# A change to a kernel

A Trainium2 kernel in raw Bass. Each change is traced through the code before it is run; then its result is given, and at the end why.

## The inputs

From the reference program:

~~~python
kernel_name = 'mk_prb_d2_jaxref_r4_91a37f'
~~~

The reference program's inputs, by name, type and shape:

~~~text
L0_attn_x: float32 [1, 4096, 256]
L0_attn_Wq: float32 [1024, 256]
L0_attn_Wk: float32 [1024, 256]
L0_attn_Wv: float32 [1024, 256]
L0_attn_Wo: float32 [256, 1024]
L0_attn_Wg: float32 [16, 256]
L0_attn_Wb: float32 [16, 256]
L0_attn_cq_w: float32 [1024, 1, 4]
L0_attn_cq_b: float32 [1024]
L0_attn_ck_w: float32 [1024, 1, 4]
L0_attn_ck_b: float32 [1024]
L0_attn_cv_w: float32 [1024, 1, 4]
L0_attn_cv_b: float32 [1024]
L0_ffn_router_w: float32 [16, 256]
L0_ffn_router_bias: float32 [16]
L0_ffn_up_proj: float32 [16, 256, 128]
L0_ffn_gate_proj: float32 [16, 256, 128]
L0_ffn_down_proj: float32 [16, 128, 256]
L0_ffn_sh_gate: float32 [256, 256]
L0_ffn_sh_up: float32 [256, 256]
L0_ffn_sh_down: float32 [256, 256]
L1_attn_Wq: float32 [256, 256]
L1_attn_bq: float32 [256]
L1_attn_Wk: float32 [256, 256]
L1_attn_bk: float32 [256]
L1_attn_Wv: float32 [256, 256]
L1_attn_bv: float32 [256]
L1_attn_Wo: float32 [256, 256]
L1_attn_bo: float32 [256]
L1_ffn_router_prob: float32 [4, 512, 4]
L1_ffn_norm_w: float32 [256]
L1_ffn_norm_b: float32 [256]
L1_ffn_q_w: float32 [256, 256]
L1_ffn_q_b: float32 [256]
L1_ffn_k_w: float32 [256, 256]
L1_ffn_k_b: float32 [256]
L1_ffn_v_w: float32 [256, 256]
L1_ffn_v_b: float32 [256]
L1_ffn_o_w: float32 [256, 256]
L1_ffn_o_b: float32 [256]
~~~

## The kernel

This version passes the check below. Parts that the changes do not touch are left out, as marked.

~~~python
from contextlib import ExitStack
import numpy as np
import concourse.bass as bass
from concourse import mybir
F32 = mybir.dt.float32
F16 = mybir.dt.float16
U32 = mybir.dt.uint32
ALU = mybir.AluOpType
ACT = mybir.ActivationFunctionType
AX = mybir.AxisListType
P = 128
T = 4096
D = 256
KC = D // P
NT = T // P
BLK = 512
NB = T // BLK
H0, KD = 16, 64
NPAIR = H0 * KD // P
C = 64
NCH = T // C
CPB = BLK // C
# ... lines 23 to 28 left out
HF = 8
DF = D // HF
# ... lines 31 to 35 left out
def shape_constants():
# ... lines 37 to 61 left out
    at = 0
    for name, a in parts.items():
        CONST_COLS[name] = (at, at + a.shape[1])
        at += a.shape[1]
    return np.ascontiguousarray(np.concatenate(list(parts.values()), 1).astype(np.float32))
# ... lines 67 to 71 left out
def wait_apart(eng, g, *waits):
    values = [eng.to_reg(value) for _, value in waits]
    eng.wait_ge(g.const_in, 16)
    for (sem, _), value in zip(waits, values):
        eng.wait_ge(sem, value)
def phase_norm_router(nc, g, ctx):
    def sb(name, shape, dt=F32):
        return ctx.enter_context(nc.sbuf_tensor(name, shape, dt))
    def ps(name, shape):
        return ctx.enter_context(nc.psum_tensor(name, shape, F32))
    sems = []
    def sem(name):
        sems.append(ctx.enter_context(nc.semaphore(name)))
        return sems[-1]
    G = BLK // P
# ... lines 87 to 106 left out
    both = sb("both", [P, G, NE])
# ... lines 108 to 131 left out
    def _(sp):
# ... lines 133 to 142 left out
        sp.wait_ge(cts_d, NB)
# ... lines 144 to 152 left out
    def _(dve):
# ... lines 154 to 163 left out
        def normalise(i):
            dve.wait_ge(rstd_d, i + 1)
            dve.wait_ge(xt_d, i * G)
            for r in range(G):
                v.tensor_scalar(xn[:, r, :], x_all[:, bass.ds(i * G + r, 1), :].rearrange("p a d -> p (a d)"),
                                mean_var[:, r, 0:1], rstd[:, r:r + 1], ALU.subtract, ALU.mult).then_inc(xn_d, 1)
# ... lines 170 to 173 left out
        def route(i):
# ... lines 175 to 186 left out
            v.reciprocal(share[:], total[:]).then_inc(wt_d, 1)
            dve.wait_ge(wt_d, i * 5 + 3)
            v.tensor_scalar(weight[:, :, 0], share[:], 0.5, None, ALU.mult).then_inc(wt_d, 1)
            dve.wait_ge(wt_d, i * 5 + 4)
            v.tensor_tensor(weight[:, :, 1], weight[:, :, 0], gap_e[:], ALU.mult).then_inc(wt_d, 1)
            dve.wait_ge(wt_d, i * 5 + 5)
            for r in range(G):
                v.tensor_scalar(first[:, r, :], g.c("iota"), top_f[:, r, 0:1], weight[:, r, 0:1],
                                ALU.is_equal, ALU.mult).then_inc(first_d, 1)
            dve.wait_ge(ct_d, i)
            for r in range(G):
                v.tensor_scalar(both[:, r, :], g.c("iota"), top_f[:, r, 1:2], weight[:, r, 1:2],
                                ALU.is_equal, ALU.mult).then_inc(first_d, 1)
# ... lines 200 to 203 left out
        with dve.Fori(0, NB - 1) as i:
# ... lines 205 to 208 left out
        add_bias(NB - 1)
        route(NB - 1)
        zg, zb = z_gates[:, :, 0:NPAIR], z_gates[:, :, NPAIR:]
        dve.wait_ge(z_d, NB)
        v.scalar_tensor_tensor(z_abs[:], zg, -1.0, zg, ALU.mult, ALU.max).then_inc(tail_v, 1)
# ... lines 214 to 218 left out
        v.reciprocal(g.beta[:], b_exp[:]).then_inc(tail_v, 1)
# ... lines 220 to 224 left out
    def _(pool):
        po = nc.gpsimd
        po.memset(g.minus_half[:], -0.5).then_inc(eps_d, 1)
        with pool.Fori(0, NB) as i:
# ... lines 229 to 233 left out
            po.tensor_copy(g.xn_t[:, :, bass.ds(i * BLK, BLK)].rearrange("p c (r t) -> p c r t", r=G),
                           xn_t[:].rearrange("p r c t -> p c r t")).then_inc(kept_d, 1)
    @block.scalar
    def _(act):
        a = nc.scalar
        def stage(i):
            act.wait_ge(lin_d, i)
            act.wait_ge(kept_d, i)
            for r in range(G):
                act.wait_ge(xt_d, i * G + (r + 1))
                a.activation(xn_t[:, r], p_xt[r][:, 0:D].rearrange("p (c t) -> p c t", c=KC), ACT.Copy).then_inc(stage_d, 1)
            act.wait_ge(lin_d, i + 1)
            a.activation(z_gates[:, bass.ds(i * CPB, CPB), :], p_gates[:, 0:CPB * 2 * NPAIR].rearrange("p (c n) -> p c n", c=CPB),
                         ACT.Copy).then_inc(z_d, 1)
# ... lines 248 to 250 left out
        def combine(i):
            act.wait_ge(ct_d, i + 1)
            a.activation(combine_t[:, bass.ds(i * BLK, BLK)], p_combine[0:NE, :], ACT.Copy).then_inc(cts_d, 1)
        stage(0)
        with act.Fori(0, NB - 1) as i:
# ... lines 256 to 258 left out
        exponential(NB - 1)
        combine(NB - 1)
# ... lines 261 to 266 left out
    def _(pe):
# ... lines 268 to 270 left out
        def products(i):
# ... lines 272 to 279 left out
            for r in range(G):
# ... lines 281 to 283 left out
                for q in range(P // C):
                    at = (r * (P // C) + q) * 2 * NPAIR
                    for h in range(2):
                        for c in range(KC):
                            last = te.matmul(p_gates[h * C:(h + 1) * C, at:at + 2 * NPAIR], xn_t[:, r, c, q * C:(q + 1) * C],
# ... lines 289 to 297 left out
        with pe.Fori(0, NB - 1) as i:
            products(i + 1)
            combine(i)
        combine(NB - 1)
# ... lines 302 to 307 left out
def phase_projections(nc, g, ctx):
    def sb(name, shape, dt=F32):
        return ctx.enter_context(nc.sbuf_tensor(name, shape, dt))
    def ps(name):
        return ctx.enter_context(nc.psum_tensor(name, [P, 512], F32))
    sems = []
    def sem(name):
        sems.append(ctx.enter_context(nc.semaphore(name)))
        return sems[-1]
# ... lines 317 to 322 left out
    raw = sb("raw", [P, RING, HALO + BLK])
    tails = sb("tails", [P, PROJ, HALO])
    conv = sb("conv", [P, RING, BLK])
# ... lines 326 to 328 left out
    square = sb("square", [P, 2, BLK])
    norm = sb("norm", [P, NPAIR, BLK])
# ... lines 331 to 341 left out
    def done(b, j):
        return b * PROJ + (j + 1)
    def blocks(engine, one):
        one(0)
        with engine.Fori(0, NB - 1) as i:
            one(i + 1)
    @block.sync
    def _(sp):
        sp.dma_start(conv_w[:], g.given["conv_w"][:, :, :, :]).then_inc(conv_in, 16)
        sp.dma_start(conv_b[:], g.given["conv_b"][:, :, :]).then_inc(conv_in, 16)
        def one(b):
            for n, name in enumerate("kqv"):
                if n == KEYS:
                    sp.wait_ge(key_d, b * NPAIR + NPAIR)
                else:
                    sp.wait_ge(done_d, done(b, (n + 1) * NPAIR - 1))
# ... lines 358 to 360 left out
        for n in range(3):
            sp.wait_ge(stored[n], 16 * NB)
    @block.tensor
    def _(pe):
        te = nc.tensor
        pe.wait_ge(g.proj_in, 16 * 3)
        def one(b):
            for j in range(PROJ):
                n, p = divmod(j, NPAIR)
                pe.wait_ge(raw_d, reused(b, j))
                for c in range(KC):
                    last = te.matmul(p_proj[j % RING][:], g.proj_w_sb[:, n, c, p * P:(p + 1) * P], g.xn_t[:, c, bass.ds(b * BLK, BLK)],
# ... lines 373 to 381 left out
    def _(act):
        a = nc.scalar
        act.wait_ge(scaled, 2)
        def one(b):
            for j in range(PROJ):
                n, p = divmod(j, NPAIR)
# ... lines 388 to 391 left out
                a.activation(raw[:, j % RING, HALO:], p_proj[j % RING][:], ACT.Copy).then_inc(raw_d, 1)
                if SQUARE_AT <= j < NPAIR + SQUARE_AT:
                    k = j - SQUARE_AT
                    act.wait_ge(norm_d, b * NPAIR + (k - 1) if k >= 2 else b * NPAIR)
                    act.wait_ge(done_d, done(b, k))
# ... lines 397 to 404 left out
    def _(dve):
        v = nc.vector
        dve.wait_ge(conv_in, 32)
        v.tensor_scalar(conv_w[:, QUERIES], conv_w[:, QUERIES], KD ** -0.5, None, ALU.mult).then_inc(scaled, 1)
        v.tensor_scalar(conv_b[:, QUERIES], conv_b[:, QUERIES], KD ** -0.5, None, ALU.mult).then_inc(scaled, 1)
        dve.wait_ge(scaled, 2)
        def one(b):
            for j in range(PROJ):
                n, p = divmod(j, NPAIR)
# ... lines 414 to 416 left out
                dve.wait_ge(raw_d, done(b, j))
                for tap in range(HALO):
                    if tap:
                        dve.wait_ge(conv_d, (b * PROJ + j) * (HALO - 1) + tap)
                    rows, cols = conv[:, j % RING, :], raw[:, j % RING, tap:tap + BLK]
                    w = conv_w[:, n, p, tap:tap + 1]
                    if tap < HALO - 1:
                        v.scalar_tensor_tensor(rows, cols, w, rows, ALU.mult, ALU.add).then_inc(conv_d, 1)
                    else:
                        chunks = "p (c t) -> p c t"
                        v.scalar_tensor_tensor(qkv[:, n, :, p, :], cols.rearrange(chunks, t=C), w, rows.rearrange(chunks, t=C),
                                               ALU.mult, ALU.add).then_inc(done_d, 1)
# ... lines 429 to 435 left out
    def _(pool):
        po = nc.gpsimd
        po.memset(tails[:], 0.0).then_inc(cleared, 1)
        pool.wait_ge(cleared, 1)
        def one(b):
            for j in range(PROJ):
                wait_apart(pool, g, (tail_d, b * PROJ + j), (done_d, reused(b, j)))
                po.tensor_copy(raw[:, j % RING, 0:HALO], tails[:, j, :]).then_inc(halo_d, 1)
                wait_apart(pool, g, (raw_d, done(b, j)), (halo_d, b * PROJ + (j + 1)))
                po.tensor_copy(tails[:, j, :], raw[:, j % RING, BLK:]).then_inc(tail_d, 1)
                for k in range(2 * (j - INVERT_AT), min(2 * (j - INVERT_AT) + 2, NPAIR)) if j >= INVERT_AT else ():
                    pool.wait_ge(rec_d, b + 1)
                    po.tensor_tensor(qkv[:, KEYS, :, k, :], qkv[:, KEYS, :, k, :], norm[:, k, :].rearrange("p (c t) -> p c t", t=C),
                                     ALU.mult).then_inc(key_d, 1)
        blocks(pool, one)
def phase_delta_experts(nc, g, ctx):
    def sb(name, shape, dt=F32):
        return ctx.enter_context(nc.sbuf_tensor(name, shape, dt))
    def ps(name, shape=None):
        return ctx.enter_context(nc.psum_tensor(name, shape or [P, NPAIR, C], F32))
    sems = []
    def sem(name):
        sems.append(ctx.enter_context(nc.semaphore("d_" + name)))
        return sems[-1]
    W = [P, NPAIR, C]
# ... lines 461 to 474 left out
    inv = sb("inv", W)
# ... lines 476 to 500 left out
    res_d, ress_d, w_d, u_d, udec_d, o_d, ocp_d = (sem(s) for s in ("res", "ress", "w", "u", "udec", "o", "ocp"))
# ... lines 502 to 514 left out
    class Counts:
        def __init__(self, eng, m, loads, group, q):
# ... lines 517 to 519 left out
            self.older = None if q is None else keep(m - 1)
            self.level = [keep(m * NL + n) for n in range(NL + 1)]
            self.loads = keep(loads * (16 * LOADS))
            self.pairs = None if q is None else keep(group * (STEPS // 2) + q // 2)
            self.paired = None if q is None else keep(group * (STEPS // 2) + q // 2 + 1)
# ... lines 525 to 533 left out
    def work_at(at):
        at, c = divmod(at, KC)
        if at < 2:
            return at, 0, c
        if at == 3 * UNITS - 1:
            return 2, UNITS - 1, c
        u, part = divmod(at + 1, 3)
        return part, u - (part == 2), c
    def unit_at(at, after):
        at -= after * KC
        part, u, c = work_at(at) if at >= 0 else (None, None, None)
# ... lines 545 to 552 left out
    def _(sp):
# ... lines 554 to 568 left out
        def group(i, last):
            each_step = NE // SHARES // STEPS
            for q in range(STEPS):
# ... lines 572 to 576 left out
                sp.wait_ge(o_d, i * STEPS + (q + 1))
# ... lines 578 to 582 left out
    def _(pe):
# ... lines 584 to 591 left out
        def of(buffer, r=None):
            if r is None:
                return lambda p, hs: buffer[hs, p, :]
            return lambda p, hs: buffer[hs, r, p, :]
        def experts(i, at):
            part, u, c = work_at(at)
# ... lines 598 to 614 left out
        def one(n, r, prepare, through):
# ... lines 616 to 624 left out
            def level_b(k):
                if prepare:
                    wait_apart(pe, g, (rows_d, n.now), (inv1_d, n.now), (up_d, n.level[k - 1]), (step_d, n.level[k]))
                    if k < NL:
                        for p, hs in heads():
                            last = te.matmul(p_low[hs, p, :], inv[hs, p, :], step[hs, p, :], start=False, stop=k == NL - 1, skip_group_check=True)
# ... lines 631 to 633 left out
                if prepare:
                    each(p_up, of(step), of(inv)).then_inc(upmm_d, 1)
# ... lines 636 to 657 left out
            if through:
# ... lines 659 to 662 left out
                last.then_inc(o_d, 1)
# ... lines 664 to 668 left out
            if prepare:
                wait_apart(pe, g, (att_d, n.now), (inv1_d, n.now))
                for p, hs in heads():
                    last = te.matmul(p_low[hs, p, :], inv[hs, p, :], g.c("eye_c")[hs, :], start=p == 0, stop=False, skip_group_check=True)
# ... lines 673 to 689 left out
    def _(act):
        a = nc.scalar
        act.wait_ge(cleared, 3)
        def one(n, r, prepare, through):
# ... lines 694 to 698 left out
            def after(at):
                u = unit_at(at, 0)
                if u is not None:
# ... lines 702 to 704 left out
            def copy_low(k):
                if prepare:
                    act.wait_ge(lowmm_d, n.level[k + 1])
                    a.activation(inv_low[:], p_low[:], ACT.Copy).then_inc(lowc_d, 1)
# ... lines 709 to 722 left out
            if through:
                act.wait_ge(res_d, n.last)
                a.activation(resid[:], p_a[:], ACT.Copy).then_inc(ress_d, 1)
# ... lines 726 to 728 left out
            if prepare:
# ... lines 730 to 732 left out
                a.activation(k_row[:, r], p_up[:], ACT.Copy).then_inc(rows_d, 1)
            fill(1)
            if through:
                act.wait_ge(proj_d, n.pairs)
                act.wait_ge(o_d, n.last)
                a.activation(o_t[:, s], p_a[:], ACT.Copy).then_inc(ocp_d, 1)
# ... lines 739 to 748 left out
            if through and s == 1:
                act.wait_ge(proj_d, n.paired)
                a.activation(g.attn_tok[:, bass.ds(n.group * (STEPS // 2) + n.q // 2, 1), :].rearrange("p a d -> p (a d)"),
                             p_b[:].rearrange("p n t -> p (n t)")[:, 0:D], ACT.Copy).then_inc(tok_d, 1)
            fill(1)
            if n.q == STEPS - 1:
                act.wait_ge(down_d, n.group * UNITS + UNITS)
                a.activation(g.xn_t[:, :, bass.ds(n.group * SUB, SUB)], p_out[:], ACT.Copy).then_inc(acc_d, 1)
        chunks(act, one)
    @block.vector
    def _(dve):
# ... lines 760 to 762 left out
        def one(n, r, prepare, through):
# ... lines 764 to 768 left out
            def after(at):
                u = unit_at(at, 1)
                if u is not None:
                    h = act_h[:, u % 2, :]
                    dve.wait_ge(tanh_d, n.group * UNITS + (u + 1))
                    v.scalar_tensor_tensor(h, h, 1.0, p_gu[u % 2][:, 0, :], ALU.add, ALU.mult).then_inc(silu_d, 1)
                    dve.wait_ge(silu_d, n.group * UNITS + (u + 1))
                    v.tensor_tensor(h, h, p_gu[u % 2][:, 1, :], ALU.mult).then_inc(glu_d, 1)
            if prepare:
# ... lines 778 to 785 left out
                v.scalar_tensor_tensor(k_g[:, r], k_t[:, r], -1.0, grow[:, r, :, 0:C], ALU.mult, ALU.mult).then_inc(kg_d, 1)
            fill(1)
            if prepare:
                dve.wait_ge(kk_d, n.now)
                dve.wait_ge(relb_d, n.now)
                v.tensor_tensor(upper[:], p_half[:], upper[:], ALU.mult).then_inc(upper_d, 1)
            fill(2)
            if prepare:
                if through:
                    dve.wait_ge(o_d, n.older)
                dve.wait_ge(rel_d, n.now)
                dve.wait_ge(qk_d, n.now)
                v.tensor_tensor(qk[:, r], p_low[:], rel[:, r, :, 1:], ALU.mult).then_inc(att_d, 1)
            fill(1)
            if through:
                dve.wait_ge(udec_d, n.older)
                dve.wait_ge(w_d, n.last)
                v.tensor_tensor(u[:], p_b[:], per_pair(g.beta, n.m - 1), ALU.mult).then_inc(u_d, 1)
# ... lines 804 to 812 left out
            for k in range(1, NL + 1):
                if prepare:
                    dve.wait_ge(half_d, n.level[k])
                    v.tensor_tensor(step[:], p_half[:], over_pairs(masks[:, k - 1, :]), ALU.mult).then_inc(step_d, 1)
                fill(2)
                if prepare:
# ... lines 819 to 825 left out
                    v.tensor_tensor(inv[:] if k < NL else inv_fin[:, r], inv[:], p_up[:], ALU.add).then_inc(up_d, 1)
# ... lines 827 to 830 left out
    def _(pool):
        po = nc.gpsimd
# ... lines 833 to 836 left out
        def one(n, r, prepare, through):
# ... lines 838 to 842 left out
            def after(at):
                i = n.group
                u = unit_at(at, 1)
                if u is not None:
# ... lines 847 to 851 left out
                    po.tensor_tensor(hidden[:, u % 2, :], act_h[:, u % 2, :], share[:, u // SHARES % 2, u % SHARES, :] if u < NE else half[:],
                                     ALU.mult).then_inc(hid_d, 1)
            if through:
                pool.wait_ge(state_d, n.last)
                po.tensor_tensor(state_dec[:], state[:], spread(grow[:, s, :, C:C + 1], W), ALU.mult).then_inc(sdec_d, 1)
            if prepare:
                pool.wait_ge(half_d, n.level[0])
                pool.wait_ge(rel_d, n.now)
                po.tensor_tensor(upper[:], rel[:, r, :, 0:C], per_pair(g.beta, n.m), ALU.mult).then_inc(relb_d, 1)
            fill(1)
            if prepare:
                pool.wait_ge(up_d, n.level[0])
                pool.wait_ge(upper_d, n.now)
                po.tensor_tensor(inv[:], upper[:], over_pairs(g.c("couples")), ALU.mult).then_inc(off_d, 1)
                pool.wait_ge(off_d, n.now)
                po.tensor_tensor(inv[:], over_pairs(g.c("eye_c")), inv[:], ALU.subtract).then_inc(inv1_d, 1)
            fill(2)
            fill(2)
            if through:
                pool.wait_ge(u_d, n.last)
                po.tensor_tensor(u_dec[:], u[:], spread(rel[:, s, :, C:C + 1], W), ALU.mult).then_inc(udec_d, 1)
            fill(1)
            if prepare:
                pool.wait_ge(grow_d, n.now)
                pool.wait_ge(qk_d, n.now)
                po.tensor_tensor(q_t[:, r], q_t[:, r], grow[:, r, :, 1:], ALU.mult).then_inc(qg_d, 1)
            fill(PLACES - 6)
        chunks(pool, one)
def phase_second_norm(nc, g, ctx):
    def sb(name, shape, dt=F32):
        return ctx.enter_context(nc.sbuf_tensor(name, shape, dt))
    def ps(name):
        return ctx.enter_context(nc.psum_tensor(name, [P, 512], F32))
    sems = []
    def sem(name):
        sems.append(ctx.enter_context(nc.semaphore("s_" + name)))
        return sems[-1]
# ... lines 889 to 921 left out
    zeros = sb("zeros", [P, BLK], F16)
# ... lines 923 to 928 left out
        sem(n) for n in ("moe", "tok", "half", "x1", "st1", "mv1", "ve1", "rs1", "xn1", "st2", "mv2", "ve2", "rs2", "z"))
    xnt_d, xns_d, zt_d, zs_d, kv_d, q_d, qk_d, v_d = (sem(n) for n in ("xnt", "xns", "zt", "zs", "kv", "q", "qk", "v"))
    kpre_d, vone_d, kmin_d, kexp_d, kf_d, sum_d, acc_d, qmin_d, qmax_d, qexp_d, qf_d = (
        sem(n) for n in ("kpre", "vone", "kmin", "kexp", "kf", "sum", "acc", "qmin", "qmax", "qexp", "qf"))
# ... lines 933 to 954 left out
    def _(sp):
# ... lines 956 to 964 left out
        def one(a, b):
            if a is not None:
                sp.wait_ge(half_d, a.free)
                sp.dma_start(x_in[:, a.r, :], g.given["x"][bass.ds(a.t * P, P), :]).then_inc(x_d[a.r], 16)
            if b is not None:
# ... lines 970 to 983 left out
    def _(pool):
        po = nc.gpsimd
# ... lines 986 to 988 left out
        def one(a, b):
# ... lines 990 to 995 left out
            if a is not None:
# ... lines 997 to 1003 left out
            if b is not None:
# ... lines 1005 to 1013 left out
    def _(pe):
        te = nc.tensor
        pe.wait_ge(w_in, 16 * LOADS)
        def one(a, b):
            if a is not None:
# ... lines 1019 to 1023 left out
            if b is None:
# ... lines 1025 to 1064 left out
    def _(act):
        a_ = nc.scalar
        act.wait_ge(ready, READY)
        def one(a, b):
            if b is None:
# ... lines 1070 to 1073 left out
            a_.activation(xn1_t[:, r], p_xn[:, 0:D].rearrange("p (c t) -> p c t", c=KC), ACT.Copy).then_inc(xns_d, 1)
# ... lines 1075 to 1090 left out
            a_.activation(qk_parts[:, r, 0], qk_f[:, r], ACT.Copy).then_inc(hi_d, 1)
            act.wait_ge(rest_d, t + 1)
            a_.activation(qk_parts[:, r, 1], qk_rest[:, r], ACT.Copy).then_inc(lo_d, 1)
        steps(act, one)
    @block.vector
    def _(dve):
# ... lines 1097 to 1100 left out
        for n in range(2):
            for c in range(KC):
                for e in range(EX):
                    v.tensor_scalar(norm_t[:, n, c, e * TILES:(e + 1) * TILES], spread(keep[:, c, e:e + 1], [P, TILES]),
                                    norm_wb[:, c, n:n + 1], None, ALU.mult).then_inc(ready, 1)
        v.tensor_scalar(qk_b[:], qk_b[:], QK_SCALE, None, ALU.mult).then_inc(ready, 1)
        v.memset(g.kv_sum[:], 0.0).then_inc(acc_d, 1)
        def one(a, b):
# ... lines 1109 to 1114 left out
                dve.wait_ge(half_d, t + 1)
                v.tensor_tensor(x1[:, r, :], x1[:, r, :], g.attn_tok[:, bass.ds(t, 1), :].rearrange("p a d -> p (a d)"), ALU.add).then_inc(x1_d, 1)
                wait_apart(dve, g, (x1_d, t + 1))
                v.bn_stats(stats[:, r, 0, :], x1[:, r, :]).then_inc(st1_d, 1)
                wait_apart(dve, g, (st1_d, t + 1))
                v.bn_aggr(mean_var[:, r, 0, :], stats[:, r, 0, :]).then_inc(mv1_d, 1)
            def normed():
                t, r = a.t, a.r
                dve.wait_ge(xnt_d, a.free)
                dve.wait_ge(rs1_d, t + 1)
                v.tensor_scalar(xn1[:, r, :], x1[:, r, :], mean_var[:, r, 0, 0:1], rstd[:, r, 0:1], ALU.subtract, ALU.mult).then_inc(xn1_d, 1)
                wait_apart(dve, g, (xn1_d, t + 1))
                v.bn_stats(stats[:, r, 1, :], xn1[:, r, :]).then_inc(st2_d, 1)
                wait_apart(dve, g, (st2_d, t + 1))
                v.bn_aggr(mean_var[:, r, 1, :], stats[:, r, 1, :]).then_inc(mv2_d, 1)
            def nested():
                t, r = a.t, a.r
                dve.wait_ge(zt_d, a.free)
                dve.wait_ge(rs2_d, t + 1)
                v.tensor_scalar(z[:, r, :], xn1[:, r, :], mean_var[:, r, 1, 0:1], rstd[:, r, 1:2], ALU.subtract, ALU.mult).then_inc(z_d, 1)
            def keys_values():
                t, r = b.t, b.r
                dve.wait_ge(sum_d, b.free)
                dve.wait_ge(kf_d, b.free)
                dve.wait_ge(kv_d, t + 1)
                v.tensor_tensor(k_pre[:, r, :], p_kv[:, 0:D], kv_b[:, 0:D], ALU.add).then_inc(kpre_d, 1)
                v.tensor_tensor(v_ones[:, r, :, 0:P], p_kv[:, D:].rearrange("p (c t) -> p c t", c=KC),
                                kv_b[:, D:].rearrange("p (c t) -> p c t", c=KC), ALU.add).then_inc(vone_d, 1)
                dve.wait_ge(kpre_d, t + 1)
                v.tensor_scalar(k_min[:, r, :], k_pre[:, r, :], 0.0, None, ALU.min).then_inc(kmin_d, 1)
            def queries():
                t, r = b.t, b.r
                dve.wait_ge(qf_d, b.free)
                dve.wait_ge(q_d, t + 1)
                for c in range(KC):
                    v.tensor_scalar(q_min[:, r, c, :], p_q[:, c * P:(c + 1) * P], q_b[:, c:c + 1], 0.0, ALU.add, ALU.min).then_inc(qmin_d, 1)
                    v.tensor_scalar(q_max[:, r, c, :], p_q[:, c * P:(c + 1) * P], q_b[:, c:c + 1], 0.0, ALU.add, ALU.max).then_inc(qmax_d, 1)
                dve.wait_ge(kexp_d, t + 1)
                v.scalar_tensor_tensor(k_feat[:, r, :], k_pre[:, r, :], 0.0, k_min[:, r, :], ALU.max, ALU.add).then_inc(kf_d, 1)
            def sums():
                t = b.t
                dve.wait_ge(v_d, t + 1)
                v.tensor_tensor(g.v_one[:, bass.ds(t, 1), :, 0:3:2, :].rearrange("p a n h d -> p (a n) h d"),
                                p_v[:, 0:D].rearrange("p (n h d) -> p n h d", h=2, d=DF), v_b[:].rearrange("p (n h d) -> p n h d", h=2, d=DF),
                                ALU.add).then_inc(vout_d, 1)
                dve.wait_ge(acc_d, t + 1)
                dve.wait_ge(sum_d, t + 1)
                v.tensor_tensor(g.kv_sum[:].rearrange("p c n -> p (c n)"), g.kv_sum[:].rearrange("p c n -> p (c n)"),
                                p_sum[:, 0:KC * (P + 1)], ALU.add).then_inc(acc_d, 1)
            if a is not None:
                residual()
            if b is not None:
                keys_values()
            if a is not None:
                normed()
            if b is not None:
                queries()
            if a is not None:
                nested()
            if b is not None:
                sums()
        steps(dve, one)
def phase_attention(nc, g, ctx):
    def sb(name, shape, dt=F32):
        return ctx.enter_context(nc.sbuf_tensor(name, shape, dt))
    sems = []
    def sem(name):
        sems.append(ctx.enter_context(nc.semaphore("a_" + name)))
        return sems[-1]
    HP = HF // 2
    NKT = T // P
    KB = T // BLK
    SUB = BLK // P
    ROW = 3 * DF
    KR = ROW + 1
    VW = 2 * DF
    NUM = (slice(0, DF), slice(3 * DF, P))
# ... lines 1192 to 1197 stand in the diff
    FINAL_AT = (20, 22, 24, 26)
    DENS_AT, DENR_AT = (1, 4), 17
    NUMS_AT = (3, 7)
    keys = sb("keys", [P, HF, T], F16)
    queries = sb("queries", [P, HP, 2, BLK], F16)
    eye_h = sb("eye_h", [P, P], F16)
    prob = sb("prob", [P, 2, 2, BLK])
    part_max = sb("part_max", [P, 2 * SUB, KB])
    row_max = sb("row_max", [P, 2 * SUB])
# ... lines 1207 to 1212 stand in the diff
    ks_block = sb("ks_block", [P, KC, P])
    den = sb("den", [P, KC, BLK])
    lin = sb("lin", [P, KC, BLK])
    lin_o = sb("lin_o", [P, KC, D])
    nest_o = sb("nest_o", [P, KC, D])
    nest_ob = sb("nest_ob", [P, KC, NB, D])
    bias = sb("bias", [P, D])
    nest_b = sb("nest_b", [P, D])
    bias_b = sb("bias_b", [P, NB, D])
    base = sb("base_block", [P, SUB, D])
    out = sb("out_tile", [P, SUB, D])
    p_s = [ctx.enter_context(nc.psum_tensor(f"p_s{n}", [P, 2, BLK], F32)) for n in range(2)]
    p_m = [ctx.enter_context(nc.psum_tensor(f"p_m{n}", [P, BLK], F32)) for n in range(2)]
    p_o = ctx.enter_context(nc.psum_tensor("p_o", [P, BLK], F32))
    p_f = ctx.enter_context(nc.psum_tensor("p_f", [P, BLK], F32))
    w_in, cleared, ready = sem("w_in"), sem("cleared"), sem("ready")
    keys_in = [sem(f"keys_in{n}") for n in range(HP)]
# ... lines 1230 to 1236 stand in the diff
    READY = 3 * NB + sum(D >> (b * EX // NB) < D for b in range(NB)) + 2 * KC
    g.used_sems = sems
    def place(h):
        return h // (HF // KC), (h % (HF // KC)) * DF
    def blocks(engine, one):
        one(0, None)
# ... lines 1243 to 1249 stand in the diff
    block = ctx.enter_context(nc.Block())
    @block.sync
    def _(sp):
        def load_queries(b, p):
            for hh in range(2):
                c, at = place(2 * p + hh)
                for n, part in enumerate((0, 0, 1)):
                    sp.dma_start(queries[n * DF:(n + 1) * DF, p, hh, :],
                                 g.parts_d[part * 2 * KC + c, at:at + DF, bass.ds(b * BLK, BLK)]).then_inc(q_in[p], 16)
        for p in range(HP):
            load_queries(0, p)
            for h in (2 * p, 2 * p + 1):
                c, at = place(h)
                for n, part in enumerate((0, 1, 0)):
                    sp.dma_start(keys[n * DF:(n + 1) * DF, h, :], g.parts_d[part * 2 * KC + KC + c, at:at + DF, 0:T]).then_inc(keys_in[p], 16)
            if p == 0:
                for dst, src in ((lin_o[:], g.given["lin_o_t"].rearrange("(c p) n -> p c n", p=P)),
                                 (nest_o[:], g.given["nest_o_t"].rearrange("(c p) n -> p c n", p=P)),
                                 (bias[:], g.given["lin_o_b"].partition_broadcast(P)), (nest_b[:], g.given["nest_o_b"].partition_broadcast(P))):
                    sp.dma_start(dst, src).then_inc(w_in, 16)
        def store(b):
            sp.wait_ge(out_d, b * SUB + SUB)
            sp.dma_start(g.out[bass.ds(b * BLK, BLK), :].rearrange("(s p) d -> p s d", p=P), out[:]).then_inc(out_out, 16)
        def one(b, before):
            sp.wait_ge(nums_d, b * KC)
            sp.dma_start(lin_q[:], g.lin_q_d[:, :, bass.ds(b * BLK, BLK)].rearrange("c p t -> p c t")).then_inc(lq_in, 16)
            for p in range(HP):
                sp.wait_ge(s_d, (b * HP + p + 1) * NKT)
                load_queries(b + 1, p)
                if p == 0:
                    if before is not None:
                        store(before)
                    sp.wait_ge(out_d, b * SUB)
                    sp.dma_start(base[:], g.base_d[bass.ds(b * BLK, BLK), :].rearrange("(s p) d -> p s d", p=P)).then_inc(base_in, 16)
        blocks(sp, one)
        store(NB - 1)
        sp.wait_ge(out_out, 16 * NB)
    @block.gpsimd
    def _(pool):
        po = nc.gpsimd
        po.tensor_copy(eye_h[:], g.c("eye")).then_inc(cleared, 1)
        po.memset(nest_ob[:], 0.0).then_inc(cleared, 1)
        pool.wait_ge(cleared, 2)
        po.memset(keys[ROW:KR, :, :], MAX_ROW).then_inc(cleared, 1)
        pool.wait_ge(w_in, 64)
        pool.wait_ge(cleared, 3)
        keep = g.c("keep").rearrange("p (c e) -> p c e", c=KC)
        for b in range(NB):
            e = b * EX // NB
            m = D >> e
            for c in range(KC):
                po.tensor_scalar(nest_ob[:, c, b, 0:m], nest_o[:, c, 0:m], keep[:, c, e:e + 1], None, ALU.mult).then_inc(ready, 1)
            po.tensor_tensor(bias_b[:, b, 0:m], bias[:, 0:m], nest_b[:, 0:m], ALU.add).then_inc(ready, 1)
            if m < D:
                po.tensor_copy(bias_b[:, b, m:], bias[:, m:]).then_inc(ready, 1)
        for c in range(KC):
            po.tensor_tensor(kv_block[:, c, :], g.kv_sum[:, c, 0:P], g.c("head_block"), ALU.mult).then_inc(ready, 1)
            po.tensor_scalar(ks_block[:, c, :], g.c("head_block"), g.kv_sum[:, c, P:], None, ALU.mult).then_inc(ready, 1)
        pool.wait_ge(ready, READY)
        def normalise(n, p):
# ... lines 1310 to 1317 stand in the diff
                    if before is not None:
                        normalise(before * HP + (HP - 1), HP - 1)
                    pool.wait_ge(attn_d, b * HF)
                    pool.wait_ge(base_in, b * 16 + 16)
                    po.tensor_tensor(base[:], base[:], spread(bias_b[:, bass.ds(b, 1), :], [P, SUB, D]), ALU.add).then_inc(bb_d, 1)
                    pool.wait_ge(bb_d, b + 1)
                    pool.wait_ge(fin_d, b * SUB)
                else:
                    normalise(b * HP + (p - 1), p - 1)
        blocks(pool, one)
        normalise(NB * HP - 1, HP - 1)
    @block.tensor
    def _(pe):
        te = nc.tensor
        def max_product(n, p, k):
            hh, sub, kb = max_step(k)
            pe.wait_ge(red_d, n * NMAX + (k - 1) if k >= 2 else n * NMAX)
            te.matmul(p_m[k % 2][:], queries[0:ROW, p, hh, sub * P:(sub + 1) * P], keys[0:ROW, 2 * p + hh, kb * BLK:(kb + 1) * BLK],
                      start=True, stop=True).then_inc(mm_d, 1)
        def max_rows(n):
            wait_apart(pe, g, (neg_d, n + 1))
            for hh in range(2):
                for sub in range(SUB):
                    last = te.matmul(p_m[hh][ROW:KR, sub * P:(sub + 1) * P], neg_max[:, hh * SUB + sub:hh * SUB + sub + 1], eye_h[:],
                                     start=True, stop=True)
            last.then_inc(row_d, 1)
        def values(n, p, j, hh):
            if hh == 0:
                if j == 0:
                    pe.wait_ge(o_d, n)
                pe.wait_ge(exp_d, n * NKT + (j + 1))
            product = te.matmul(p_o[64 * hh:64 * hh + VW, :], g.v_one[:, j, p, hh:hh + 2, :].rearrange("p a d -> p (a d)"), prob[:, j % 2, hh, :],
                                start=j == 0, stop=j == NKT - 1)
            if hh == 1:
                product.then_inc(pv_d, 1)
        def final(b, s):
            if s == 0:
                pe.wait_ge(lin_d, b * KC + KC)
                pe.wait_ge(attn_d, b * HF + HF)
            pe.wait_ge(out_d, b * SUB + s)
            for c in range(KC):
                te.matmul(p_f[:, 0:D], lin[:, c, s * P:(s + 1) * P], lin_o[:, c, :], start=c == 0, stop=False)
            for c in range(KC):
                last = te.matmul(p_f[:, 0:D], attn[:, c, s * P:(s + 1) * P], nest_ob[:, c, bass.ds(b, 1), :].rearrange("p a d -> p (a d)"),
                                 start=False, stop=c == KC - 1)
            last.then_inc(fin_d, 1)
        pe.wait_ge(q_in[0], 16 * LOADS)
        pe.wait_ge(keys_in[0], 16 * LOADS)
        for k in range(NMAX):
            max_product(0, 0, k)
        pe.wait_ge(cleared, 3)
        max_rows(0)
        def one(b, before):
            for p in range(HP):
                n = b * HP + p
# ... lines 1373 to 1379 stand in the diff
                    last.then_inc(s_d, 1)
                    if j == 0:
                        pe.wait_ge(keys_in[nxt], 16 * LOADS)
# ... lines 1383 to 1391 stand in the diff
                        final(before, FINAL_AT.index(j))
                    if p == 1 and j in DENS_AT:
                        c = DENS_AT.index(j)
                        if c == 0:
                            pe.wait_ge(ready, READY)
                            pe.wait_ge(lq_in, b * 16 + 16)
                            pe.wait_ge(out_d, b * SUB)
                        else:
                            pe.wait_ge(dene_d, b * KC + c)
                        te.matmul(p_f[:], ks_block[:, c, :], lin_q[:, c, :], start=True, stop=True).then_inc(dens_d, 1)
                    if p == 3 and j in NUMS_AT:
                        c = NUMS_AT.index(j)
                        pe.wait_ge(dene_d, b * KC + KC)
                        pe.wait_ge(lin_d, b * KC + c)
# ... lines 1406 to 1414 stand in the diff
    def _(act):
        a = nc.scalar
        def copy_rows(n, p):
            act.wait_ge(row_d, n + 1)
# ... lines 1419 to 1434 stand in the diff
        def max_reduce(n, k):
            hh, sub, kb = max_step(k)
            dve.wait_ge(mm_d, n * NMAX + (k + 1))
            v.tensor_reduce(part_max[:, hh * SUB + sub, kb:kb + 1], p_m[k % 2][:], AX.X, ALU.max).then_inc(red_d, 1)
        def max_end(n):
            dve.wait_ge(row_d, n)
            dve.wait_ge(red_d, n * NMAX + NMAX)
            v.tensor_reduce(row_max[:], part_max[:], AX.X, ALU.max).then_inc(max_d, 1)
            dve.wait_ge(max_d, n + 1)
            v.tensor_scalar(neg_max[:], row_max[:], -1.0 / MAX_ROW, None, ALU.mult).then_inc(neg_d, 1)
        def take(n):
            dve.wait_ge(attn_d, n * 2)
# ... lines 1447 to 1455 stand in the diff
                dve.wait_ge(out_out, b * 16)
            dve.wait_ge(fin_d, b * SUB + (s + 1))
            v.tensor_tensor(out[:, s, :], p_f[:, 0:D], base[:, s, :], ALU.add).then_inc(out_d, 1)
        for k in range(NMAX):
            max_reduce(0, k)
        max_end(0)
        def one(b, before):
            for p in range(HP):
                n = b * HP + p
                if p > 0:
                    done = b * HP + (p - 1)
                elif before is not None:
# ... lines 1468 to 1479 stand in the diff
                    if p == 0 and before is not None and j - 1 in FINAL_AT:
                        add_base(before, FINAL_AT.index(j - 1))
                    if p == 1 and j - 1 in DENS_AT:
                        c = DENS_AT.index(j - 1)
                        if c == 0:
                            dve.wait_ge(lin_d, b * KC)
                        dve.wait_ge(dens_d, b * KC + (c + 1))
                        v.tensor_scalar(den[:, c, :], p_f[:], 1e-6, None, ALU.add).then_inc(dene_d, 1)
                    if p in (1, 2) and DENR_AT <= j < DENR_AT + PIECES:
                        c, i = p - 1, j - DENR_AT
                        dve.wait_ge(dene_d, b * KC + (c + 1))
                        piece = den[:, c, i * PW:(i + 1) * PW]
                        v.reciprocal(piece, piece).then_inc(denr_d, 1)
                    if p == 3 and j - 1 in NUMS_AT:
                        c = NUMS_AT.index(j - 1)
                        if c == 0:
                            dve.wait_ge(fin_d, b * SUB)
                            dve.wait_ge(denr_d, (b + 1) * (KC * PIECES))
                        dve.wait_ge(nums_d, b * KC + (c + 1))
                        v.tensor_tensor(lin[:, c, :], p_f[:], den[:, c, :], ALU.mult).then_inc(lin_d, 1)
# ... lines 1500 to 1506 stand in the diff
def clear_semaphores(nc, g):
    runs = []
    for num in sorted(sem.num for sem in g.used_sems):
        if runs and num == runs[-1][1]:
            runs[-1][1] = num + 1
        else:
            runs.append([num, num + 1])
    for start, end in runs:
        nc.gpsimd.sem_clear(range(start, end))
def build(nc, shapes):
    g = Shared()
    g.given = {name: nc.dram_tensor(name, shape, F32, kind="ExternalInput").ap() for name, shape in shapes.items()}
    g.const_d = g.given["constants"]
    g.out = nc.dram_tensor("out", (T, D), F32, kind="ExternalOutput").ap()
    g.chunks_d = {n: nc.dram_tensor(f"{n}_d", (NCH, P, NPAIR * C), F32, kind="Internal").ap() for n in "kqv"}
    g.sums_d = nc.dram_tensor("sums_d", (NCH, 2, NPAIR * C), F32, kind="Internal").ap()
    g.combine_d = nc.dram_tensor("combine_d", (NE, T), F32, kind="Internal").ap()
    g.parts_d = nc.dram_tensor("parts_d", (2 * 2 * KC, P, T + BLK), F16, kind="Internal").ap()
    g.lin_q_d = nc.dram_tensor("lin_q_d", (KC, P, T), F32, kind="Internal").ap()
    g.base_d = nc.dram_tensor("base_d", (T, D), F32, kind="Internal").ap()
    with ExitStack() as whole:
        def sb(name, shape, dt=F32):
            return whole.enter_context(nc.sbuf_tensor(name, shape, dt))
        until_norm = whole.enter_context(ExitStack())
        g.xn_t = until_norm.enter_context(nc.sbuf_tensor("xn_t_all", [P, KC, T], F32, side="right"))
        g.const = sb("const", list(CONSTANTS.shape))
        g.c = lambda name: g.const[:, CONST_COLS[name][0]:CONST_COLS[name][1]]
        g.minus_half = sb("minus_half", [P, 1])
        g.beta = sb("beta", [P, NCH, NPAIR])
        g.cum = sb("cum", [P, NCH, NPAIR])
        g.proj_in = whole.enter_context(nc.semaphore("proj_in"))
        g.experts_in = whole.enter_context(nc.semaphore("experts_in"))
        g.const_in = whole.enter_context(nc.semaphore("const_in"))
        rows = "(c p) n -> p c n"
        with ExitStack() as until_sum:
            def sb3(name, shape):
                return until_sum.enter_context(nc.sbuf_tensor(name, shape, F32))
            g.gate_w_sb = sb3("gate_w_sb", [P, KC, NE, HID])
            g.up_w_sb = sb3("up_w_sb", [P, KC, NE, HID])
            g.down_w_sb = sb3("down_w_sb", [HID, NE, D])
            g.sh_gate_sb = sb3("sh_gate_sb", [P, KC, 2 * HID])
            g.sh_up_sb = sb3("sh_up_sb", [P, KC, 2 * HID])
            g.sh_down_sb = sb3("sh_down_sb", [P, 2, D])
            g.expert_loads = [(g.down_w_sb[:], g.given["down_w"].rearrange("e p d -> p e d")),
                              (g.sh_gate_sb[:], g.given["sh_gate_t"].rearrange(rows, p=P)), (g.sh_up_sb[:], g.given["sh_up_t"].rearrange(rows, p=P)),
                              (g.sh_down_sb[:], g.given["sh_down_t"].rearrange(rows, p=P))]
            for c in range(KC):
                g.expert_loads += [(g.gate_w_sb[:, c], g.given["gate_p"][:, c * P:(c + 1) * P, :].rearrange("e p h -> p e h")),
                                   (g.up_w_sb[:, c], g.given["up_w"][:, c * P:(c + 1) * P, :].rearrange("e p h -> p e h"))]
            with nc.sbuf_tensor("proj_w_sb", [P, 3, KC, H0 * KD], F32) as g.proj_w_sb:
                g.proj_loads = [(g.proj_w_sb[:, n], g.given[w].rearrange(rows, p=P)) for n, w in enumerate(("wk_t", "wq_t", "wv_t"))]
                with ExitStack() as ctx:
                    phase_norm_router(nc, g, ctx)
                clear_semaphores(nc, g)
                with ExitStack() as ctx:
                    phase_projections(nc, g, ctx)
                clear_semaphores(nc, g)
            g.attn_tok = until_norm.enter_context(nc.sbuf_tensor("attn_tok", [P, NT, D], F32, side="right"))
            with ExitStack() as ctx:
                phase_delta_experts(nc, g, ctx)
            clear_semaphores(nc, g)
        g.v_one = sb("v_one", [P, NT, HF // 2, 3, DF])
        g.kv_sum = sb("kv_sum", [P, KC, P + 1])
        with ExitStack() as ctx:
            phase_second_norm(nc, g, ctx)
        until_norm.close()
        with ExitStack() as ctx:
            phase_attention(nc, g, ctx)
INPUTS = {}
def lay_out(inputs):
    a = {k: np.asarray(v) for k, v in inputs.items()}
    out = {"x": a["L0_attn_x"][0], "constants": CONSTANTS}
    out["router_wt"] = a["L0_ffn_router_w"].T
    out["router_bias"] = a["L0_ffn_router_bias"]
    wg = a["L0_attn_Wg"].reshape(NPAIR, 2, D)
    wb = a["L0_attn_Wb"].reshape(NPAIR, 2, D)
    out["gate_wt"] = np.concatenate([wg.transpose(2, 1, 0), wb.transpose(2, 1, 0)], 2)
# ... lines 1584 to 1612 left out
~~~

## The check

Each version is built for the chip and then run in the instruction-level simulator with its race detector on. The run must end, and the outputs must be finite and agree with the reference within bounds. A version can fail by a data race, a semaphore race, a deadlock, NaN or inf, wrong values, a read of memory that it has not written, or a refusal by the build. The simulator fills memory that was never written with NaN and refuses most reads of bytes that still belong to an earlier tile.

## Change 1, to the kernel above

~~~diff
--- before.py
+++ after.py
@@ -1192,6 +1192,7 @@
     DEN = (slice(DF, 2 * DF), slice(2 * DF, 3 * DF))
     NMAX = 2 * SUB * KB
     MAX_END = NKT - 3
+    THIRD_AT = (10, 12, 14, 26, 27, 28)
     PIECES = 8
     PW = BLK // PIECES
     MAX_ROW = 2.0 ** 15
@@ -1207,6 +1208,7 @@
     neg_max = sb("neg_max", [P, 2 * SUB], F16)
     o_raw = sb("o_raw", [P, BLK])
     o_inv = sb("o_inv", [P, BLK])
+    o_num = sb("o_num", [P, BLK])
     attn = sb("attn", [P, KC, BLK])
     lin_q = sb("lin_q", [P, KC, BLK])
     kv_block = sb("kv_block", [P, KC, P])
@@ -1230,7 +1232,7 @@
     q_in = [sem(f"q_in{n}") for n in range(HP)]
     s_d, exp_d, pv_d, mm_d, red_d, max_d, neg_d, row_d, rowc_d = (
         sem(n) for n in ("s", "exp", "pv", "mm", "red", "max", "neg", "row", "rowc"))
-    o_d, inv_d, attn_d = sem("o"), sem("inv"), sem("attn")
+    o_d, num_d, inv_d, attn_d = sem("o"), sem("num"), sem("inv"), sem("attn")
     lq_in, base_in, dens_d, dene_d, denr_d, nums_d, lin_d, fin_d, bb_d, out_d, out_out = (
         sem(n) for n in ("lq_in", "base_in", "dens", "dene", "denr", "nums", "lin", "fin", "bb", "out", "out_out"))
     LOADS = 6
@@ -1243,7 +1245,8 @@
         with engine.Fori(0, NB - 1) as i:
             one(i + 1, i)
     def max_steps(j):
-        return range(NMAX * j // MAX_END, NMAX * (j + 1) // MAX_END) if j < MAX_END else range(0)
+        start = 2 * j + sum(t < j for t in THIRD_AT)
+        return range(start, start + 2 + (j in THIRD_AT)) if j < MAX_END else range(0)
     def max_step(k):
         hh, rest = divmod(k, NMAX // 2)
         return (hh,) + divmod(rest, KB)
@@ -1310,8 +1313,9 @@
             for hh in range(2):
                 c, at = place(2 * p + hh)
                 pool.wait_ge(attn_d, n * 2 + hh)
-                pool.wait_ge(inv_d, (n * 2 + hh + 1) * PIECES)
-                po.tensor_tensor(attn[at:at + DF, c, :], o_raw[NUM[hh], :], o_inv[NUM[hh], :], ALU.mult).then_inc(attn_d, 1)
+                pool.wait_ge(num_d, n * 2 + hh + 1)
+                pool.wait_ge(inv_d, (n + 1) * PIECES)
+                po.tensor_tensor(attn[at:at + DF, c, :], o_num[DEN[hh], :], o_inv[DEN[hh], :], ALU.mult).then_inc(attn_d, 1)
         def one(b, before):
             for p in range(HP):
                 if p == 0:
@@ -1373,7 +1377,7 @@
                 nxt = (p + 1) % HP
                 pe.wait_ge(rowc_d, n * 2 + 2)
                 for j in range(NKT):
-                    pe.wait_ge(exp_d, n * NKT + (j - 1) if j >= 2 else n * NKT)
+                    pe.wait_ge(exp_d, n * NKT + (j - 1) if before is not None or p > 0 or j > 0 else 0)
                     for hh in range(2):
                         last = te.matmul(p_s[j % 2][:, hh, :], keys[0:KR, 2 * p + hh, j * P:(j + 1) * P], queries[0:KR, p, hh, :],
                                          start=True, stop=True)
@@ -1383,9 +1387,13 @@
                         pe.wait_ge(q_in[nxt], (b + 1) * (16 * LOADS) if p < HP - 1 else (b + 2) * (16 * LOADS))
                     for k in max_steps(j)[:2]:
                         max_product(n + 1, nxt, k)
-                    if j >= 1:
-                        for hh in range(2):
+                    for hh in range(2):
+                        if j > 0:
                             values(n, p, j - 1, hh)
+                        elif p > 0:
+                            values(b * HP + (p - 1), p - 1, NKT - 1, hh)
+                        elif before is not None:
+                            values(before * HP + (HP - 1), HP - 1, NKT - 1, hh)
                     for k in max_steps(j)[2:]:
                         max_product(n + 1, nxt, k)
                     if p == 0 and before is not None and j in FINAL_AT:
@@ -1406,9 +1414,9 @@
                         te.matmul(p_f[:], kv_block[:, c, :], lin_q[:, c, :], start=True, stop=True).then_inc(nums_d, 1)
                     if j == NKT - 2:
                         max_rows(n + 1)
-                for hh in range(2):
-                    values(n, p, NKT - 1, hh)
         blocks(pe, one)
+        for hh in range(2):
+            values(NB * HP - 1, HP - 1, NKT - 1, hh)
         for s in range(SUB):
             final(NB - 1, s)
     @block.scalar
@@ -1419,16 +1427,26 @@
             for hh in range(2):
                 a.activation(queries[ROW:KR, p, hh, :], p_m[hh][ROW:KR, :], ACT.Copy).then_inc(rowc_d, 1)
         copy_rows(0, 0)
+        def take_nums(n):
+            act.wait_ge(attn_d, n * 2)
+            act.wait_ge(o_d, n + 1)
+            for hh in range(2):
+                a.activation(o_num[DEN[hh], :], o_raw[NUM[hh], :], ACT.Copy).then_inc(num_d, 1)
         def one(b, before):
             for p in range(HP):
                 n = b * HP + p
                 for j in range(NKT):
-                    act.wait_ge(pv_d, n * NKT + (j - 1) if j >= 2 else n * NKT)
+                    act.wait_ge(pv_d, n * NKT + (j - 1) if before is not None or p > 0 or j > 0 else 0)
                     act.wait_ge(s_d, n * NKT + (j + 1))
                     a.activation(prob[:, j % 2], p_s[j % 2][:], ACT.Exp, scale=SCORE_SCALE).then_inc(exp_d, 1)
+                    if j == 1 and p > 0:
+                        take_nums(b * HP + (p - 1))
+                    elif j == 1 and before is not None:
+                        take_nums(before * HP + (HP - 1))
                     if j == NKT - 2:
                         copy_rows(n + 1, (p + 1) % HP)
         blocks(act, one)
+        take_nums(NB * HP - 1)
     @block.vector
     def _(dve):
         v = nc.vector
@@ -1447,9 +1465,8 @@
             dve.wait_ge(pv_d, n * NKT + NKT)
             v.tensor_copy(o_raw[:], p_o[:]).then_inc(o_d, 1)
         def invert(n, i):
-            hh, i = divmod(i, PIECES)
             dve.wait_ge(o_d, n + 1)
-            v.reciprocal(o_inv[NUM[hh], i * PW:(i + 1) * PW], o_raw[DEN[hh], i * PW:(i + 1) * PW]).then_inc(inv_d, 1)
+            v.reciprocal(o_inv[:, i * PW:(i + 1) * PW], o_raw[:, i * PW:(i + 1) * PW]).then_inc(inv_d, 1)
         def add_base(b, s):
             if s == 0:
                 dve.wait_ge(bb_d, b + 1)
@@ -1468,12 +1485,12 @@
                     done = before * HP + (HP - 1)
                 else:
                     done = None
-                if done is not None:
-                    take(done)
                 for j in range(NKT):
                     for k in max_steps(j):
                         max_reduce(n + 1, k)
-                    if done is not None and 1 <= j <= 2 * PIECES:
+                    if done is not None and j == 0:
+                        take(done)
+                    if done is not None and 1 <= j <= PIECES:
                         invert(done, j - 1)
                     if j == MAX_END:
                         max_end(n + 1)
@@ -1500,7 +1517,7 @@
         blocks(dve, one)
         last = NB * HP - 1
         take(last)
-        for i in range(2 * PIECES):
+        for i in range(PIECES):
             invert(last, i)
         for s in range(SUB):
             add_base(NB - 1, s)
~~~

### Trace

**Step 1. Hunks in order.**
- `THIRD_AT` and `max_steps`: the maxima schedule over j.
- `o_num`: new [128, 512] F32 SBUF buffer. `num_d`: new semaphore.
- `normalise` (Pool): waits `num_d` and a rescaled `inv_d`, and multiplies `o_num[DEN]` by `o_inv[DEN]`.
- PE: the `exp_d` wait before scores changes at j = 0; `values` for j = 31 moves into j = 0 of the next head pair; a pair of calls follows the loops.
- ACT: `take_nums`, called after exp j = 1 and at the end; the `pv_d` wait changes at j = 0.
- DVE: `invert` covers all 128 partitions in 8 pieces; `take` moves after the j = 0 reductions; the tail loop is 8 long.

**Step 2. The maxima schedule.** `NMAX` = 2·4·8 = 64 and `MAX_END` = 29. At j = 0 start = 0, range 0..1. At j = 10 start = 20, range 20..22. At j = 11 start = 23. At j = 26 start = 55, three steps, so 58, then 61; at j = 28 start = 56 + 5 = 61, range 61..63. The total is 58 + 6 = 64 with no gap. PE takes `[:2]` and `[2:]`, and DVE takes all, in the same order. `max_end` at j = 29 still follows k = 63.

**Step 3. Layout of p_o.** DF = 32 follows from D/HF. `values` with hh = 0 writes rows 0:64 from slots 0,1; hh = 1 writes rows 64:128 from slots 1,2. `sums` writes values into slots `0:3:2`, so numerators sit in rows 0:32 and 96:128, which is `NUM`, and denominators in 32:64 and 64:96, which is `DEN`. `take_nums` moves 0:32 to 32:64 and 96:128 to 64:96. The reciprocal stays in place, so `o_inv[DEN[hh]]` is 1/den of the same head in the same lane. The product is the same ratio as before.

**Step 4. Does the full-height reciprocal bring inf?** It now also inverts numerators in `NUM` rows, which nobody reads from `o_inv`. All 128 rows of `o_raw` are written by `take`, so nothing unwritten is read. A numerator is a weighted sum of 4096 values with a bias; inf needs an exact or near-subnormal zero. That is improbable on drawn inputs, though no line excludes it.

**Step 5. Scores buffer p_s at the boundary.** Number the steps G = 32n + j. Step G reuses the buffer of G − 2, so `exp_d` ≥ G − 1 is needed. n = 0, j = 0: waits 0. n = 0, j = 1: 0. n = 1, j = 0: 31, so exp 30 is done, same bank pair as 32. n = 1, j = 1: 32. Last pair n = 31, j = 31: 1022 = 992 + 30. The parity holds because 32 is even. The conditional's precedence makes the whole sum the true branch.

**Step 6. prob at the boundary.** ACT at G writes `prob[:, G%2]`, last read by values(G − 2). `pv_d` ≥ G − 1 is asked. For n = 1, j = 0 this is 31, meaning values(30), slot 0. The late values(31) reads slot 1, which exp at G = 33 overwrites only after `pv_d` ≥ 32. `pv_d` rises only on the hh = 1 product, and the Trainium skill's TensorE page states that matmuls complete in program order, so hh = 0 is covered.

**Step 7. p_o across pairs.** At j = 0 of pair n, PE issues scores, max products 0 and 1, then values(n − 1, 31) with `stop`. The j argument is 31, so it waits `exp_d` ≥ 32n. At j = 1, values(n, 0) waits `o_d` ≥ n, which `take(n − 1)` gives after `pv_d` ≥ 32n. So the `start` product cannot meet the DVE read of that bank. For b ≥ 1, p = 0, the call uses `before * HP + 3` and p = 3, which is n − 1. The final call uses 31 and p = 3. Every j of every pair is issued once.

**Step 8. Can j = 0 or 1 lock?** PE max products 0 and 1 need reductions of the previous round only, plus the loads already awaited. DVE reduces those two, then takes, waiting `pv_d` ≥ 32n, which PE supplies next. ACT runs exp(32n), needing scores(32n) and `pv_d` ≥ 32n − 1; then exp(32n + 1), needing `pv_d` ≥ 32n and scores at j = 1, which need only exp(32n − 1). Then `take_nums` waits `o_d` ≥ n, from DVE. No cycle.

**Step 9. The attn_d waits.** `take(n − 1)` and `take_nums(n − 1)` ask `attn_d` ≥ 2(n − 1), that is normalise(n − 2). Its inputs were issued by ACT at j = 1 and by DVE at j = 1..8 of pair n − 1. Could Pool be held at p = 0 by `base_in`? That load waits for scores of p = 0, then `store(before)`, whose additions run at j = 21..27 of p = 0. Those need final at j = 20..26, which needs normalise of the previous last pair, called first in Pool's p = 0. Pool then does normalise(4b) in p = 1, while the first instruction asking for it is `take(4b + 1)` at p = 2. No ring.

**Step 10. Hazards on o_raw, o_num, o_inv.** `take(n)` overwrites `o_raw`, read by ACT and by DVE inversions of n − 1. Its `attn_d` ≥ 2n comes after Pool's hh = 1 product, which waited `num_d` ≥ 2n and `inv_d` ≥ 8n. Both readers are therefore finished by semaphore, not by queue order. ACT overwriting `o_num` has the same `attn_d` ≥ 2n. `invert(n)` overwrites `o_inv` only after `o_d` ≥ n + 1, hence after the same wait in `take`.

**Step 11. Counts.** `num_d` gains 2 per pair; hh = 0 waits 2n + 1 and hh = 1 waits 2n + 2. ScalarE is strict FIFO in the skill's PSUM page, and both increments are its own, so 2n + 1 is met by the first copy alone. `inv_d` gains 8 per pair: j = 1..8 in the loop, 8 in the tail, and (n + 1)·8 awaited. For n = 31, the tail gives `take(31)`, 8 inversions, `take_nums(31)`, normalise(31), then `final(NB − 1)`; 256 and 64 match.

**Step 12. Denser triple steps on PE.** The third product waits for the reduction two steps earlier. DVE reduces before its other work at that j. At j = 26, final waits `out_d` for the addition DVE did at j = 25, whose products were all issued. At j = 28, k = 63 waits for k = 61's reduction, issued by DVE at once.

**Step 13. Legality and room.** ACT copies SBUF to SBUF with 32 rows at starts 0, 32, 64, 96. Pool's two inputs are SBUF with equal starts. DVE's reciprocal has one input at partition 0. `o_num` adds 2 KiB; the printed buffers live here sum to about 200,250 bytes of about 208 KiB, and the constants' width is not printed, so the exact total cannot be formed, with roughly 12 KiB for them.

**Step 14. Weighing.** No fault is found. The riskiest new access is the late values(31) into `p_o` beside the next pair's `start`; `pe.wait_ge(o_d, n)` with `dve.wait_ge(pv_d, n * NKT + NKT)` closes it. Residual risks are a zero numerator under the reciprocal, space, and the −1 term in a register wait. The forecast is a pass.

Verdict before the run: it passes the check (chance of passing: 88 in 100).

### Result

The version passed the check. It also gave the right result on a Trainium2 chip.

## Why change 1 passed

A near version failed with a data race:

~~~text
PsumBankConflict: PSUM bank conflict (core 0): Activation READ(p_o) and the earlier DVE READ(p_o) both use PSUM bank 6, partitions 0-31, and nothing orders them: the earlier instruction is DVE instruction #3330 and engine Activation is only synchronized with DVE instructions through #3327.
Prior Instruction I-15322 : DVE TensorCopy wait:S[a_pv]>=32 out=[dt.float32@o_raw_set:[[512, 128], [1, 512]]] in=[dt.float32@p_o_set:[[512, 128], [1, 512]]]  update:S[a_o]++1
Current Instruction I-14019 : ACT Activation wait:S[a_pv]>=32 out=[dt.float32@o_num_set+16384:[[512, 32], [1, 512]]] in=[dt.float32@p_o_set:[[512, 32], [1, 512]], 0, 1, 0] func=ActivationFunctionType.Copy  update:S[a_num]++1
~~~

From that version to this one:

~~~diff
--- before.py
+++ after.py
@@ -1350,5 +1350,4 @@
                 if j == 0:
                     pe.wait_ge(o_d, n)
-                    pe.wait_ge(num_d, n * 2)
                 pe.wait_ge(exp_d, n * NKT + (j + 1))
             product = te.matmul(p_o[64 * hh:64 * hh + VW, :], g.v_one[:, j, p, hh:hh + 2, :].rearrange("p a d -> p (a d)"), prob[:, j % 2, hh, :],
@@ -1431,7 +1430,7 @@
         def take_nums(n):
             act.wait_ge(attn_d, n * 2)
-            act.wait_ge(pv_d, n * NKT + NKT)
+            act.wait_ge(o_d, n + 1)
             for hh in range(2):
-                a.activation(o_num[DEN[hh], :], p_o[NUM[hh], :], ACT.Copy).then_inc(num_d, 1)
+                a.activation(o_num[DEN[hh], :], o_raw[NUM[hh], :], ACT.Copy).then_inc(num_d, 1)
         def one(b, before):
             for p in range(HP):
@@ -1441,7 +1440,7 @@
                     act.wait_ge(s_d, n * NKT + (j + 1))
                     a.activation(prob[:, j % 2], p_s[j % 2][:], ACT.Exp, scale=SCORE_SCALE).then_inc(exp_d, 1)
-                    if j == 0 and p > 0:
+                    if j == 1 and p > 0:
                         take_nums(b * HP + (p - 1))
-                    elif j == 0 and before is not None:
+                    elif j == 1 and before is not None:
                         take_nums(before * HP + (HP - 1))
                     if j == NKT - 2:
~~~

The easiest place to break is the numerators' way out of `p_o`. In the near version both DVE and ACT read that bank after the same count. DVE's `take` is the TensorCopy `wait:S[a_pv]>=32`, and ACT's `take_nums` is the Copy activation with the same wait, writing `o_num` from row 32 (offset 16384 = 32·512). Nothing orders the two reads, and the message names bank 6, partitions 0-31. The rule is in the message and in the skill's PSUM page: two different engines on one bank and quadrant collide, two reads included.

This version has `act.wait_ge(o_d, n + 1)` and reads `o_raw[NUM[hh], :]`. ACT leaves the PSUM bank entirely, and `o_d`, raised by the `tensor_copy`, orders its SBUF read after that write. PE's wait on `num_d` can go: `pe.wait_ge(o_d, n)` covers the only remaining reader of `p_o`. `o_raw` is rewritten only after `attn_d` ≥ 2n, and Pool's product behind that count waited for `num_d` ≥ 2n and `inv_d` ≥ 8n, so both readers are done. Moving `take_nums` from j = 0 to j = 1 is placement; that it gives DVE time for the copy is likely, not run.

The trace in hindsight. Steps 7, 8 and 10 decide it: `o_d` guards `p_o` against the next `start`, `take_nums` waits for `o_d`, and `attn_d` ≥ 2n guards `o_raw`, `o_num` and `o_inv`. The trace never says outright that ACT's copy avoids a PSUM read beside DVE's, which is the point the near version broke; it follows from the operands it listed. Recounted: 64 maxima, 256 on `inv_d`, 64 on `num_d`, 1022 at the last score wait, 200,252 bytes without the constants. Step 13 rests on the unprinted constants' width. The result settles that doubt about space and the −1 term of step 14; of the zero numerator of step 4 it shows only that it did no harm for these inputs, since nobody reads those rows of `o_inv`.

To carry over. When a second engine is given part of a PSUM result that another engine already copies out, check that their reads of the bank are ordered, since two reads collide too. If it reads the SBUF copy instead, check the wait on the copy's semaphore and the wait that guards the copy's next overwrite.
